# A change to a kernel

A Trainium2 kernel in raw Bass. Each change is traced through the code before it is run; then its result is given, and at the end why.

## The inputs

From the reference program:

~~~python
kernel_name = 'mk_conv_attn_hybrid_d2_conv_nchw256_r4_55dfe7'
~~~

The reference program's inputs, by name, type and shape:

~~~text
x: float32 [32, 64, 56, 56]
L0_conv_weight: float32 [64, 64, 3, 3]
L1_attn_W_q: float32 [64, 32]
L1_attn_W_k: float32 [64, 32]
L1_attn_W_v: float32 [64, 32]
L1_attn_W_o: float32 [32, 64]
L1_attn_b_o: float32 [64]
L1_ffn_Wr: float32 [64, 8]
L1_ffn_br: float32 [8]
L1_ffn_W1: float32 [8, 64, 64]
L1_ffn_b1: float32 [8, 64]
L1_ffn_g1: float32 [8, 64]
L1_ffn_be1: float32 [8, 64]
L1_ffn_m1: float32 [8, 64]
L1_ffn_v1: float32 [8, 64]
L1_ffn_W2: float32 [8, 64, 64]
L1_ffn_b2: float32 [8, 64]
L1_ffn_g2: float32 [8, 64]
L1_ffn_be2: float32 [8, 64]
L1_ffn_m2: float32 [8, 64]
L1_ffn_v2: float32 [8, 64]
L1_ffn_Wo: float32 [8, 64, 64]
L1_ffn_bo: float32 [8, 64]
~~~

## The kernel

This version passes the check below. Parts that the changes do not touch are left out, as marked.

~~~python
import numpy as np
import concourse.bass as bass
from concourse import mybir
from contextlib import ExitStack
F32, F32R = mybir.dt.float32, mybir.dt.float32r
ALU, ACT, AX = mybir.AluOpType, mybir.ActivationFunctionType, mybir.AxisListType
P = 128
C = 64
HW = 56
PAIRS = HW // 2
HALF = PAIRS * HW
S = 2 * HALF
U = 32
HID, EXP = 64, 8
EP = EXP // 2
CH = 4
CW = HALF // CH
CP = PAIRS // CH
QC = 8
QW = HALF // QC
KB = -(-S // P)
SP = KB * P
MC = 7
MW = S // MC
KS = 3 * U
MR = 4
NMR = -(-KB // MR)
AHEAD = 5
PADW = HW + 2
RB = -(-HALF // P)
RW = RB * P
# ... lines 32 to 35 left out
SPLIT = HALF // P
TURNS = [[(slice(0, P), 0, SPLIT), (slice(0, U), SPLIT, SPLIT + 1)],
         [(slice(U, 2 * U), SPLIT, SPLIT + 1), (slice(2 * U, P), SPLIT, SPLIT + 1),
          (slice(0, P), SPLIT + 1, KB - 1), (slice(0, 2 * U), KB - 1, KB)]]
GROUP = 3
ROUNDS = KB // GROUP
TURN = 1
VISIT = TURN * GROUP
BLOCKS = ROUNDS * GROUP
SLOT = QC * BLOCKS
VISITS = SLOT // VISIT
HELD, SUMS = 16, 8
THIRD = 2 * (-(-QW // GROUP))
DVE_LAG = 0
VALUE_AFTER = HELD - VISIT
VISIT_AT, DOOR = 0.0, 1
# ... lines 52 to 54 left out
PREPARE_AT = (0.4, 2.6, 5.3, 7.6, 19.2, 19.9, 25.4, 28.1, 30.6, 32.6, 35.9, 38.6)
# ... lines 56 to 62 left out
    at = n * VISIT + VISIT + VALUE_AFTER + VISIT_AT
# ... lines 64 to 104 left out
        at = PREPARE_AT[n]
# ... lines 106 to 112 left out
    for first, count, start, end, stage in ((0, ahead, BORDER, SLOT - LAST_MAX, "prepare"), (ahead, KB - ahead, 0.5, BORDER - 6, "attend")):
# ... lines 114 to 127 left out
    def __init__(self, slot, use, after, x_use, x_before):
        self.slot, self.use, self.after, self.x_use, self.x_before = slot, use, after, x_use, x_before
# ... lines 130 to 136 left out
    def __init__(self, c):
        self.c, self.parity = c, c % 2
    def count(self, per, n):
        return self.c * per + n
# ... lines 141 to 143 left out
def wait_apart(engine, semaphore, value, passed):
    wait(engine, semaphore, value)
    engine.sem_inc(passed, 1)
ACT_LAG = 0.9
def walk(engine, images, lag, step):
    order = timeline(lag)
    x_total = [0]
    def slot(normalize, prepare, attend, norms):
        stages = {"normalize": normalize, "prepare": prepare, "attend": attend, "norms": norms}
        uses, after, x_uses = {}, {}, {}
        for _, stage, kind, args in order:
# ... lines 155 to 161 left out
        at = attend if attend is not None else norms
        for _, stage, kind, args in order:
            if stages[stage] is not None:
                x_use = x_uses.get((stage, "project", args[:1]) if kind == "divide" else (stage, kind, args))
                place = Place(None if attend is None and norms is None else at, uses.get((kind, args)), after.get((kind, args)),
                              x_use, x_total[0])
                step(stage, kind, stages[stage], place, *args)
        x_total[0] += len(x_uses)
# ... lines 170 to 176 stand in the diff
    with ctx:
        def sb(name, shape, dt=F32):
            return ctx.enter_context(nc.sbuf_tensor(name, shape, dt))
        def sem(name):
            return ctx.enter_context(nc.semaphore(name))
        block, pair = sb("block", [P, P]), sb("pair", [P, P])
        eps5, turned_to = sb("eps5", [P, 1]), sb("turned_to", [P, 1])
        conv_st = sb("conv_st", [P, 4, 3, P], F32R)
        wq_st, wk_st = sb("wq_st", [P, 4, U]), sb("wk_st", [P, 4, U])
        wv_st = sb("wv_st", [P, 2, U])
# ... lines 187 to 193 stand in the diff
        gm, gsq, gvar, gln, gs, gb = (sb(n, [P, 1]) for n in ("gm", "gsq", "gvar", "gln", "gs", "gb"))
        tres, xn = sb("tres", [P, HALF]), sb("xn", [P, HALF])
        sq, rstd = sb("sq", [P, 2, CW]), sb("rstd", [P, 2, CW])
# ... lines 197 to 216 left out
        pb = [ctx.enter_context(nc.psum_tensor(f"bank{j}", [P, 512], F32)) for j in range(8)]
# ... lines 218 to 224 left out
        pad_hi, pad_lo = sem("pad_hi"), sem("pad_lo")
# ... lines 226 to 232 left out
        row_ready = [sem(f"row_ready{r}") for r in range(NMR)]
# ... lines 234 to 245 left out
        with nc.Block() as block1:
            @block1.sync
            def _(sp):
                def load(dst, src):
                    sp.dma_start(dst, src).then_inc(loaded_w, 16)
# ... lines 251 to 265 left out
                def step(stage, kind, im, place, *a):
                    n, par = im.c, im.parity
                    if kind == "fetch":
# ... lines 269 to 275 left out
                        for h in range(2):
                            sp.dma_start(xpk[h * C:(h + 1) * C, :].rearrange("c (r w) -> c r w", w=HW), x_rows[n, h]).then_inc(xpk_loaded, 16)
                    elif kind == "row":
                        r, = a
                        blocks = slice(r * MR, min((r + 1) * MR, KB))
                        n0, n1 = blocks.start * P, min(blocks.stop * P, S)
                        sp.wait_ge(rowmax_ready, im.count(NMR, r + 1))
                        sp.dma_start(row_dram[par, blocks, :].rearrange("b p -> p b"), row_max[:, par, blocks].bitcast(F32),
                                     allow_slow_non_contiguous=True).then_inc(row_bounced, 16)
                        sp.wait_ge(row_bounced, im.count(16 * NMR, 16 * r + 16))
                        sp.dma_start(qs[par][KS:KS + 1, n0:n1].bitcast(F32), row_dram[par:par + 1].rearrange("a b p -> a (b p)")[:, n0:n1]).then_inc(row_ready[r], 16)
                    elif kind == "store":
# ... lines 288 to 293 stand in the diff
                sp.wait_ge(x2_stored, 16 * images)
            @block1.gpsimd
            def _(gp):
# ... lines 297 to 352 left out
            def _(dve):
# ... lines 354 to 373 left out
                def step(stage, kind, im, place, *a):
# ... lines 375 to 405 left out
                    elif stage == "prepare":
# ... lines 407 to 416 left out
                        elif kind == "proj":
# ... lines 418 to 421 left out
                            if n < 2:
                                src = src.rearrange("p (c i) -> p c i", i=QW)
                            dve.wait_ge(part_hi, im.count(4 * CH, 4 * q + n + 1))
                            v.tensor_tensor(dst, src, dst.bitcast(F32), ALU.subtract).then_inc(m_used, 1)
                        elif kind == "values":
                            n, = a
                            dve.wait_ge(v_done, im.count(2, n + 1))
                            for rows, b0, b1 in TURNS[n]:
                                at = (b0 - n * SPLIT) * U
                                last = v.transpose(vs[par][rows, b0:b1, 0:U], xb[rows, at:at + (b1 - b0) * U].rearrange("p (b u) -> p b u", u=U))
# ... lines 432 to 437 stand in the diff
                    elif kind == "divide":
                        c, n = a
                        cols = slice(c * QW, (c + 1) * QW)
                        if n < 2:
                            half = slice(n * QW // 2, (n + 1) * QW // 2)
                            v.reciprocal(rden[:, half], xb[:, QW + half.start:QW + half.stop]).then_inc(divided, 1)
                            return
                        if n == 2:
                            dve.wait_ge(divided, im.count(3 * QC, 3 * c + 2))
                            v.tensor_tensor(xb[:, QW:2 * QW], xb[:, 0:QW], rden[:], ALU.mult).then_inc(divided, 1)
                        else:
                            dve.wait_ge(divided, im.count(3 * QC, 3 * c + 3))
# ... lines 450 to 459 left out
            def _(act):
# ... lines 461 to 463 left out
                def step(stage, kind, im, place, *a):
# ... lines 465 to 481 left out
                    elif stage == "prepare":
# ... lines 483 to 494 left out
                        elif kind == "proj":
                            q, n = a
                            src = m_bank[place.bank()][0:KS, 0:CW]
                            if n < 2:
                                src = src.rearrange("p (c i) -> p c i", i=QW)
                            act.wait_ge(m_done, place.m(place.use + 1))
                            s.activation(proj_cols((qs, ks)[n // 2][par], slice(0, KS), q, n), src, ACT.Copy).then_inc(part_hi, 1)
                    elif kind == "score":
                        c, k = a
                        n = c * KB + k
                        act.wait_ge(s_done, im.count(QC * KB, n + 1))
# ... lines 506 to 511 stand in the diff
                        q, = a
                        if kind == "mean":
                            act.wait_ge(x_used, place.x(place.x_use + 1))
                            s.activation(sq2[:, q % 2, :], piece(xn2, q), ACT.Square).then_inc(sq2_ready, 1)
                        elif kind == "var":
# ... lines 517 to 519 left out
                            s.activation(rstd2[:, q % 2, :], xb[:, 0:CW], ACT.Ln, bias=eps5[:]).then_inc(x_used, 1)
                            act.wait_ge(x_used, place.x(place.x_use + 1))
                            s.activation(rstd2[:, q % 2, :], rstd2[:, q % 2, :], ACT.Exp, scale=-0.5).then_inc(rstd2_ready, 1)
                walk(act, images, ACT_LAG, step)
            @block1.tensor
            def _(pe):
# ... lines 526 to 533 left out
                def step(stage, kind, im, place, *a):
# ... lines 535 to 613 left out
                    elif kind == "values":
# ... lines 615 to 618 left out
                        for j in range(4):
                            blocks = [b for b in range(KB) if n * HALF <= b * P + j * U < (n + 1) * HALF and b * P + j * U < S]
                            at = blocks[0] * P + j * U - n * HALF
                            to = (blocks[0] - n * SPLIT) * U
                            size = len(blocks)
                            moving = turn_view(at, size)
                            last = mm(xb[j * U:(j + 1) * U, to:to + size * U], wv_st[:, n, :], moving, start=True, stop=True)
                        last.then_inc(v_done, 1)
# ... lines 627 to 717 stand in the diff
                links = [0]
                def link(ins):
# ... lines 720 to 933 stand in the diff
def constants():
    n = np.arange(P)
# ... lines 936 to 944 stand in the diff
    nc = bacc.Bacc("TRN2", target_bir_lowering=False, num_devices=1)
    arrays, args = {}, []
    for name, a in [(n, inputs[n]) for n in INPUTS] + list(constants().items()):
        a = np.ascontiguousarray(a)
        arrays[f"in_{name}_dram"] = a
        args.append(nc.dram_tensor(f"in_{name}_dram", a.shape, F32, kind="ExternalInput").ap())
    shape = tuple(inputs["x"].shape)
    out = nc.dram_tensor("out_dram", shape, F32, kind="ExternalOutput").ap()
# ... lines 953 to 955 left out
~~~

## The check

Each version is built for the chip and then run in the instruction-level simulator with its race detector on. The run must end, and the outputs must be finite and agree with the reference within bounds. A version can fail by a data race, a semaphore race, a deadlock, NaN or inf, wrong values, a read of memory that it has not written, or a refusal by the build. The simulator fills memory that was never written with NaN and refuses most reads of bytes that still belong to an earlier tile.

## Change 1, to the kernel above

~~~diff
--- before.py
+++ after.py
@@ -170,7 +170,7 @@
     stage_of = [Image(n) for n in range(images)]
     for n in range(images + 3):
         slot(*(stage_of[n - k] if 0 <= n - k < images else None for k in range(4)))
-def attention_phase(nc, images, x, conv_w, w_q, w_k, w_v, w_o, b_o, ident_in, block_in, pair_in, t2_dram, x2_dram, row_dram, ident, feat):
+def attention_phase(nc, images, x, conv_w, w_q, w_k, w_v, w_o, b_o, ident_in, block_in, pair_in, t2_dram, x2_dram, row_dram, ident, feat, xin, experts):
     x_rows = x.rearrange("i c (r a) w -> i a c r w", a=2)
     x_flat = x.rearrange("i c h w -> i c (h w)")
     ctx = ExitStack()
@@ -187,7 +187,6 @@
         wo_st, den_st = sb("wo_st", [P, C]), sb("den_st", [P, C])
         ones = sb("ones", [P, U])
         bo_col = sb("bo_col", [P, 1])
-        xin = sb("xin", [P, S])
         xpk = sb("xpk", [P, HALF])
         pad = sb("pad", [P, HW + 2, PADW], F32R)
         stats, mv2 = sb("stats", [P, MC, 6]), sb("mv2", [P, 2])
@@ -288,6 +287,10 @@
                         sp.wait_ge(xn2_ready, im.count(CH, CH))
                         sp.dma_start(t2_dram[n].rearrange("a c n -> (a c) n"), t2[:, par, :]).then_inc(t2_stored[par], 16)
                         sp.dma_start(x2_dram[n].rearrange("a c n -> (a c) n"), xn2[:]).then_inc(x2_stored, 16)
+                        if n == images - 2:
+                            sp.wait_ge(pad_hi, images * CH)
+                            sp.wait_ge(pad_lo, images * CH)
+                            experts.load(sp)
                 walk(sp, images, 0.0, step)
                 for j in range(2):
                     sp.wait_ge(t2_stored[j], 16 * images // 2)
@@ -432,6 +435,10 @@
                             last.then_inc(x_used, 1)
                     elif kind == "project":
                         c, = a
+                        if c == QC - 3 and im.c == images - 1:
+                            experts.zero(dve)
+                        if c == QC - 1 and im.c == images - 1:
+                            experts.fold(dve)
                         dve.wait_ge(proj_done, im.count(QC, c + 1))
                         if c == 0 and im.c:
                             wait(dve, t2_stored[par], im.c // 2 * 16)
@@ -506,6 +513,8 @@
                         s.activation(probs[:, held(c, k), :], s_bank[n % 3][:, 0:2 * QW], ACT.Exp, scale=SCALE).then_inc(p_ready, 1)
                     elif kind == "gather":
                         c, = a
+                        if c == QC - 2 and im.c == images - 1:
+                            experts.roots(act)
                         act.wait_ge(o_done, im.count(QC, c + 1))
                         s.activation(osb[:, c % 2, :], o_bank[:, 0:2 * QW], ACT.Copy).then_inc(o_saved, 1)
                     elif stage == "norms" and kind in ("mean", "var"):
@@ -627,91 +636,204 @@
                 walk(pe, images, 0.0, step)
 def rows_of(w):
     return w.rearrange("(e a) h k -> a h e k", a=2)
-def expert_phase(nc, images, w_r, b_r, w1, b1, g1, be1, m1, v1, w2, b2, g2, be2, m2, v2, w3, b3, select_in,
-                 t2_dram, x2_dram, out, ident, feat):
+class Parameters:
+    def __init__(self, nc, sem, spare, w_r, b_r, w1, b1, g1, be1, m1, v1, w2, b2, g2, be2, m2, v2, w3, b3):
+        self.nc = nc
+        self.spare, self.used = spare, 0
+        self.w_r, self.b_r, self.w1, self.w2, self.w3, self.b3, self.g2, self.v2 = w_r, b_r, w1, w2, w3, b3, g2, v2
+        self.firsts = (("b1", b1), ("g1", g1), ("be1", be1), ("m1", m1), ("v1", v1))
+        self.seconds = (("b2", b2), ("g2", g2), ("be2", be2), ("m2", m2), ("v2", v2))
+        self.loaded, self.zeroed, self.logs_ready, self.powers_ready, self.chain, self.ready = (
+            sem(n) for n in ("par_loaded", "par_zeroed", "par_logs", "par_powers", "par_chain", "par_ready"))
+        self.w1f = self.carve(P, EXP * HID).rearrange("p (e h) -> p e h", e=EXP)
+        self.w2f = self.carve(P, EXP * HID).rearrange("p (e h) -> p e h", e=EXP)
+        self.w3f = self.carve(P, EP * C).rearrange("p (e h) -> p e h", e=EP)
+        self.g2row, self.s2row = self.carve(P, EXP * HID), self.carve(P, EXP * HID)
+        self.cols = {n: self.carve(P, 2 * EP) for n, _ in self.firsts}
+        self.cols.update({n: self.carve(P, EP) for n, _ in self.seconds})
+        self.tmp = {n: self.carve(P, 2 * EP if n[-1] == "1" else EP)
+                    for n in ("l1", "r1", "s1", "d1", "p1", "c1", "l2", "r2", "s2", "d2", "p2", "c2", "n2")}
+        self.c2_st = self.carve(P, EP * EXP).rearrange("p (e n) -> p e n", e=EP)
+        self.eps3 = self.carve(P, 1)
+        self.b3f = self.carve(EXP, C)
+        self.wr_sb, self.br_row = self.carve(P, EXP), self.carve(P, EXP)
+    def carve(self, rows, size):
+        at, self.used = self.used, self.used + size
+        return self.spare[0:rows, at:at + size]
+    LOADS = 16 * (2 * 19 + 4)
+    def load(self, sp):
+        def load(dst, src):
+            sp.dma_start(dst, src).then_inc(self.loaded, 16)
+        for h in range(2):
+            rows = slice(h * C, (h + 1) * C)
+            load(self.w1f[rows], self.w1.rearrange("e d h -> d e h"))
+            load(self.w2f[rows], self.w2.rearrange("e h k -> h e k"))
+            load(self.wr_sb[rows], self.w_r)
+            load(self.w3f[rows], rows_of(self.w3)[h])
+            for name, src in self.firsts + self.seconds:
+                sp.dma_start(self.cols[name][rows, 0:EP], src.rearrange("(e a) h -> a h e", a=2)[h], allow_slow_non_contiguous=True).then_inc(self.loaded, 16)
+            for name, src in self.firsts:
+                sp.dma_start(self.cols[name][rows, EP:2 * EP], src.rearrange("(e a) h -> a h e", a=2)[1 - h], allow_slow_non_contiguous=True).then_inc(self.loaded, 16)
+        load(self.b3f, self.b3)
+        load(self.br_row, self.b_r.partition_broadcast(P))
+        load(self.g2row, self.g2.rearrange("e k -> (e k)").partition_broadcast(P))
+        load(self.s2row, self.v2.rearrange("e k -> (e k)").partition_broadcast(P))
+    def roots(self, act):
+        s, tmp, cols = self.nc.scalar, self.tmp, self.cols
+        act.wait_ge(self.loaded, self.LOADS)
+        act.wait_ge(self.zeroed, 2)
+        s.activation(tmp["l1"], cols["v1"], ACT.Ln, bias=self.eps3)
+        s.activation(tmp["l2"], cols["v2"], ACT.Ln, bias=self.eps3)
+        s.activation(self.s2row, self.s2row, ACT.Ln, bias=self.eps3).then_inc(self.logs_ready, 1)
+        act.wait_ge(self.logs_ready, 1)
+        s.activation(tmp["r1"], tmp["l1"], ACT.Exp, scale=-0.5)
+        s.activation(tmp["r2"], tmp["l2"], ACT.Exp, scale=-0.5)
+        s.activation(self.s2row, self.s2row, ACT.Exp, scale=-0.5).then_inc(self.powers_ready, 1)
+    def zero(self, dve):
+        v = self.nc.vector
+        dve.wait_ge(self.loaded, self.LOADS)
+        v.memset(self.c2_st, 0.0).then_inc(self.zeroed, 1)
+        v.memset(self.eps3, 1e-3).then_inc(self.zeroed, 1)
+    def fold(self, dve):
+        v, tmp, cols = self.nc.vector, self.tmp, self.cols
+        links = [0]
+        def link(ins):
+            links[0] += 1
+            ins.then_inc(self.chain, 1)
+            dve.wait_ge(self.chain, links[0])
+        dve.wait_ge(self.zeroed, 2)
+        dve.wait_ge(self.powers_ready, 1)
+        for n in "12":
+            v.tensor_tensor(tmp["s" + n], cols["g" + n], tmp["r" + n], ALU.mult)
+            link(v.tensor_tensor(tmp["d" + n], cols["b" + n], cols["m" + n], ALU.subtract))
+            link(v.tensor_tensor(tmp["p" + n], tmp["d" + n], tmp["s" + n], ALU.mult))
+            link(v.tensor_tensor(tmp["c" + n], tmp["p" + n], cols["be" + n], ALU.add))
+        v.tensor_scalar(tmp["n2"], tmp["c2"], -1.0, None, ALU.mult)
+        link(v.tensor_tensor(self.s2row, self.s2row, self.g2row, ALU.mult))
+        v.tensor_tensor(self.w2f, self.w2f, self.s2row.rearrange("p (e m) -> p e m", e=EXP), ALU.mult)
+        for e in range(EXP):
+            rows = slice((e % 2) * HID, (e % 2 + 1) * HID)
+            last = v.tensor_copy(self.c2_st[rows, e // 2, e:e + 1], tmp["c2"][rows, e // 2:e // 2 + 1])
+        last.then_inc(self.ready, 1)
+class Unit:
+    def __init__(self, n, groups):
+        self.n = n
+        self.e, self.pair = n % EP, n // EP
+        self.p = self.pair % 2
+        self.piece, self.at = self.pair // (2 * groups), self.pair % (2 * groups) * 2
+        self.half, self.r = self.piece // CH, self.piece % CH
+def expert_phase(nc, images, par, t2_dram, x2_dram, gate_dram, out, ident, feat):
     out_rows = out.rearrange("i c (r a) w -> i a c r w", a=2)
     groups = images // 4
+    units = [Unit(n, groups) for n in range(2 * CH * groups * 2 * EP)]
+    pairs = units[::EP]
+    per_piece = len(pairs) // (2 * CH)
+    tmp = par.tmp
     ctx = ExitStack()
     with ctx:
         def sb(name, shape, dt=F32):
             return ctx.enter_context(nc.sbuf_tensor(name, shape, dt))
         def sem(name):
             return ctx.enter_context(nc.semaphore(name))
-        eps3 = sb("eps3", [P, 1])
-        select = sb("select", [EXP, EP, P])
-        w1f = sb("w1f", [P, EXP, HID])
-        w2f = sb("w2f", [P, EXP, HID])
-        w3f = sb("w3f", [P, EP, C])
-        g2row, v2row, r2row, s2row = (sb(n, [P, EXP * HID]) for n in ("g2row", "v2row", "r2row", "s2row"))
-        cols = {n: sb("col_" + n, [P, 2 * EP if n[-1] == "1" else EP]) for n in ("b1", "g1", "be1", "m1", "v1", "b2", "g2", "be2", "m2", "v2")}
-        tmp = {n: sb("tmp_" + n, [P, 2 * EP if n[-1] == "1" else EP])
-               for n in ("l1", "r1", "s1", "d1", "p1", "c1", "l2", "r2", "s2", "d2", "p2", "c2", "n2")}
-        c2_st = sb("c2_st", [P, EP, EXP])
-        b3f, b3w = sb("b3f", [EXP, C]), sb("b3w", [EXP, 2, C])
-        wr_sb, br_row = sb("wr_sb", [P, EXP]), sb("br_row", [P, EXP])
+        b3w = sb("b3w", [EXP, 2, C])
         NB = 2 * RB
         logits, shifted, powers, gates = (sb(n, [P, NB, EXP]) for n in ("logits", "shifted", "powers", "gates"))
         top, total, inverse = sb("top", [P, NB]), sb("total", [P, NB]), sb("inverse", [P, NB])
         gates_t = sb("gates_t", [EXP, 2 * RW])
-        gate_w = sb("gate_w", [P, EP, CW])
-        bias_w = sb("bias_w", [P, CW])
-        xs = sb("xs", [P, 4, CW])
+        gate_w = sb("gate_w", [P, 2, EP, CW])
+        bias_w = sb("bias_w", [P, 2 * CH, CW])
+        xs = sb("xs", [P, 2, 2, CW])
         res = sb("res", [P, 2, CW])
         h1, h2 = sb("h1", [P, 2, 2, CW]), sb("h2", [P, 2, 2, CW])
         fin = sb("fin", [P, 2, CW])
-        pb = [ctx.enter_context(nc.psum_tensor(f"ebank{j}", [P, 2, 512], F32)) for j in range(4)]
-        bank1, bank2, bank3, bank4 = pb
-        a_bank = (bank1, bank4)
-        loaded, filled, cols_ready, row_ready, chain, w_ready = (sem(n) for n in ("loaded2", "filled2", "cols_ready", "rows_ready2", "chain2", "w_ready2"))
-        c2_ready, b3_done, logits_done, shift_ready, powers_ready, gates_ready, turned, turn_saved = (
-            sem(n) for n in ("c2_ready", "b3_done", "logits_done", "shift_ready", "powers_ready", "gates_ready", "turned", "turn_saved"))
-        half_done = sem("half_done")
-        gate_done, gate_saved, gate_passed = sem("gate_done"), sem("gate_saved"), sem("gate_passed")
+        l1_bank = [ctx.enter_context(nc.psum_tensor(f"l1_bank{j}", [P, 512], F32)) for j in range(3)]
+        l2_bank = ctx.enter_context(nc.psum_tensor("l2_bank", [P, 2, 512], F32))
+        even_bank = [ctx.enter_context(nc.psum_tensor(f"even_bank{j}", [P, 512], F32)) for j in range(2)]
+        odd_bank = ctx.enter_context(nc.psum_tensor("odd_bank", [P, 512], F32))
+        chain = sem("chain2")
+        b3_done, logits_done, shift_ready, powers_ready, gates_ready, turned, turn_saved = (
+            sem(n) for n in ("b3_done", "logits_done", "shift_ready", "powers_ready", "gates_ready", "turned", "turn_saved"))
+        b3_ready, gates_stored, gates_loaded, bias_done, bias_saved = (
+            sem(n) for n in ("b3_ready", "gates_stored", "gates_loaded", "bias_done", "bias_saved"))
         xs_loaded, res_loaded = ([sem(f"{n}{p}") for p in range(2)] for n in ("xs_loaded", "res_loaded"))
-        a_done, c_done, res_ready, fin_ready, stored = ([sem(f"{n}{p}") for p in range(2)] for n in ("a_done", "c_done", "res_ready", "fin_ready", "stored"))
-        tile_passed = sem("tile_passed")
-        a_half, h1_ready, b_done, h2_ready = (
-            sem(n) for n in ("a_half", "h1_ready", "b_done", "h2_ready"))
-        TURN_BANKS = -(-NB // 4)
+        xs_used, l3_done, res_ready, odd_used, fin_ready, stored = (
+            [sem(f"{n}{p}") for p in range(2)] for n in ("xs_used", "l3_done", "res_ready", "odd_used", "fin_ready", "stored"))
+        l1_done, h1_ready, l2_done, h2_ready = (sem(n) for n in ("l1_done", "h1_ready", "l2_done", "h2_ready"))
+        def part(dram, q, j):
+            return dram[q.at + j, q.half, :, q.r * CW:(q.r + 1) * CW]
+        def load_pair(sp, q):
+            for j in range(2):
+                sp.dma_start(xs[0:C, q.p, j, :], part(x2_dram, q, j)).then_inc(xs_loaded[q.p], 16)
+                sp.dma_start(xs[C:P, q.p, j, :], part(x2_dram, q, j ^ 1)).then_inc(xs_loaded[q.p], 16)
+        def load_res(sp, q):
+            for h in range(2):
+                sp.dma_start(res[h * C:(h + 1) * C, q.p, :], part(t2_dram, q, h)).then_inc(res_loaded[q.p], 16)
+        def load_gates(sp, piece):
+            at = piece // CH * RW + piece % CH * CW
+            for a in range(2):
+                src = gate_dram.rearrange("(e a) n -> a e n", a=2)[a, :, at:at + CW]
+                sp.dma_start(gate_w[a * HID:(a + 1) * HID, piece % 2, :, :], src.partition_broadcast(HID)).then_inc(gates_loaded, 16)
+        TURNS = -(-NB // 4)
+        turn_bank = even_bank
+        def turn_cols(n):
+            return slice(4 * n * P, min(4 * n + 4, NB) * P)
+        def turns_for(piece):
+            return (piece // CH * RW + piece % CH * CW + CW - 1) // (4 * P) + 1
+        def store(gp, q):
+            gp.wait_ge(fin_ready[q.p], q.pair // 2 + 1)
+            for h in range(2):
+                dst = out_rows[q.at + h, q.half, :, q.r * CP:(q.r + 1) * CP, :]
+                gp.dma_start(dst, fin[h * C:(h + 1) * C, q.p, :].rearrange("c (r w) -> c r w", w=HW)).then_inc(stored[q.p], 16)
         with nc.Block() as block2:
             @block2.sync
             def _(sp):
-                def load(dst, src):
-                    sp.dma_start(dst, src).then_inc(loaded, 16)
-                load(select[:], select_in)
-                for h in range(2):
-                    load(w1f[h * C:(h + 1) * C, :, :], w1.rearrange("e d h -> d e h"))
-                    load(w2f[h * C:(h + 1) * C, :, :], w2.rearrange("e h k -> h e k"))
-                    load(wr_sb[h * C:(h + 1) * C, :], w_r)
-                    load(w3f[h * C:(h + 1) * C, :, :], rows_of(w3)[h])
-                    for name, src in (("b1", b1), ("g1", g1), ("be1", be1), ("m1", m1), ("v1", v1), ("b2", b2), ("g2", g2), ("be2", be2), ("m2", m2), ("v2", v2)):
-                        sp.dma_start(cols[name][h * C:(h + 1) * C, 0:EP], src.rearrange("(e a) h -> a h e", a=2)[h], allow_slow_non_contiguous=True).then_inc(loaded, 16)
-                    for name, src in (("b1", b1), ("g1", g1), ("be1", be1), ("m1", m1), ("v1", v1)):
-                        sp.dma_start(cols[name][h * C:(h + 1) * C, EP:2 * EP], src.rearrange("(e a) h -> a h e", a=2)[1 - h], allow_slow_non_contiguous=True).then_inc(loaded, 16)
-                load(b3f[:], b3)
-                load(br_row[:], b_r.partition_broadcast(P))
-                load(g2row[:], g2.rearrange("e k -> (e k)").partition_broadcast(P))
-                load(v2row[:], v2.rearrange("e k -> (e k)").partition_broadcast(P))
-            LOADS = 16 * (1 + 2 * 19 + 4)
+                for q in pairs[0:2]:
+                    load_pair(sp, q)
+                    load_res(sp, q)
+                for n in range(TURNS):
+                    sp.wait_ge(turn_saved, n + 1)
+                    sp.dma_start(gate_dram[:, turn_cols(n)], gates_t[:, turn_cols(n)]).then_inc(gates_stored, 16)
+                    for piece in range(2):
+                        if turns_for(piece) == n + 1:
+                            sp.wait_ge(gates_stored, 16 * n + 16)
+                            load_gates(sp, piece)
+                sp.wait_ge(gates_stored, 16 * TURNS)
+                for q in pairs[1:]:
+                    before = pairs[(q.n // EP) - 1]
+                    if q.n // EP >= 2:
+                        sp.wait_ge(xs_used[q.p], q.pair // 2)
+                        load_pair(sp, q)
+                    if q.pair % per_piece == 0 and q.piece + 1 < 2 * CH:
+                        sp.wait_ge(h2_ready, q.n)
+                        load_gates(sp, q.piece + 1)
+                    if q.n // EP >= 2:
+                        sp.wait_ge(fin_ready[q.p], q.pair // 2)
+                        load_res(sp, q)
             @block2.gpsimd
             def _(gp):
-                gp.memset(c2_st[:], 0.0).then_inc(filled, 1)
-                gp.memset(eps3[:], 1e-3).then_inc(filled, 1)
+                for q in pairs:
+                    gp.wait_ge(res_loaded[q.p], 32 * (q.pair // 2 + 1))
+                    gp.wait_ge(bias_saved, q.piece + 1)
+                    gp.tensor_tensor(res[:, q.p, :], res[:, q.p, :], bias_w[:, q.piece, :], ALU.add).then_inc(res_ready[q.p], 1)
+                    if q.pair:
+                        store(gp, pairs[q.pair - 1])
+                store(gp, pairs[-1])
+                for p in range(2):
+                    gp.wait_ge(stored[p], 32 * len(pairs) // 2)
             @block2.scalar
             def _(act):
                 s = nc.scalar
-                act.preload_act_table_set("natural_log_exp_and_others")
-                act.wait_ge(loaded, LOADS)
-                act.wait_ge(filled, 2)
-                s.activation(tmp["l1"][:], cols["v1"][:], ACT.Ln, bias=eps3[:])
-                s.activation(tmp["l2"][:], cols["v2"][:], ACT.Ln, bias=eps3[:])
-                s.activation(r2row[:], v2row[:], ACT.Ln, bias=eps3[:]).then_inc(row_ready, 1)
-                act.wait_ge(row_ready, 1)
-                s.activation(tmp["r1"][:], tmp["l1"][:], ACT.Exp, scale=-0.5)
-                s.activation(tmp["r2"][:], tmp["l2"][:], ACT.Exp, scale=-0.5)
-                s.activation(s2row[:], r2row[:], ACT.Exp, scale=-0.5).then_inc(row_ready, 1)
                 act.wait_ge(shift_ready, 1)
                 s.activation(powers[:], shifted[:], ACT.Exp).then_inc(powers_ready, 1)
+                for n in range(2 * CH):
+                    act.wait_ge(bias_done, n + 1)
+                    s.activation(bias_w[:, n, :], l1_bank[n % 3][:, 0:CW], ACT.Copy).then_inc(bias_saved, 1)
+                for u in units:
+                    act.wait_ge(l1_done, u.n + 1)
+                    for j in range(2):
+                        at = j * EP + u.e
+                        s.activation(h1[:, u.n % 2, j, :], l1_bank[(2 * u.n + j) % 3][:, 0:CW], ACT.Relu,
+                                     bias=tmp["c1"][:, at:at + 1], scale=tmp["s1"][:, at:at + 1]).then_inc(h1_ready, 1)
             @block2.vector
             def _(dve):
                 v = nc.vector
@@ -720,214 +842,130 @@
                     links[0] += 1
                     ins.then_inc(chain, 1)
                     dve.wait_ge(chain, links[0])
-                dve.wait_ge(loaded, LOADS)
-                dve.wait_ge(filled, 2)
-                dve.wait_ge(row_ready, 2)
-                for n in "12":
-                    v.tensor_tensor(tmp["s" + n][:], cols["g" + n][:], tmp["r" + n][:], ALU.mult)
-                    link(v.tensor_tensor(tmp["d" + n][:], cols["b" + n][:], cols["m" + n][:], ALU.subtract))
-                    link(v.tensor_tensor(tmp["p" + n][:], tmp["d" + n][:], tmp["s" + n][:], ALU.mult))
-                    link(v.tensor_tensor(tmp["c" + n][:], tmp["p" + n][:], cols["be" + n][:], ALU.add))
-                v.tensor_scalar(tmp["n2"][:], tmp["c2"][:], -1.0, None, ALU.mult)
-                link(v.tensor_tensor(s2row[:], s2row[:], g2row[:], ALU.mult))
-                v.tensor_tensor(w2f[:], w2f[:], s2row[:].rearrange("p (e m) -> p e m", e=EXP), ALU.mult)
-                for e in range(EXP):
-                    rows = slice((e % 2) * HID, (e % 2 + 1) * HID)
-                    last = v.tensor_copy(c2_st[rows, e // 2, e:e + 1], tmp["c2"][rows, e // 2:e // 2 + 1])
-                last.then_inc(c2_ready, 1)
                 dve.wait_ge(b3_done, 1)
-                v.tensor_tensor(b3w[:, 0, :], bank4[0:EXP, 0, 0:C], b3f[:], ALU.add)
-                v.tensor_tensor(b3w[:, 1, :], bank4[0:EXP, 0, 0:C], b3f[:], ALU.add)
+                v.tensor_tensor(b3w[:, 0, :], odd_bank[0:EXP, 0:C], par.b3f, ALU.add)
+                v.tensor_tensor(b3w[:, 1, :], odd_bank[0:EXP, 0:C], par.b3f, ALU.add).then_inc(b3_ready, 1)
                 dve.wait_ge(logits_done, 1)
-                link(v.scalar_tensor_tensor(logits[:], bank4[:, 1, 0:NB * EXP].rearrange("p (b e) -> p b e", e=EXP), 1.0 / images,
-                                            br_row[:].rearrange("p (b e) -> p b e", b=1).broadcast_to([P, NB, EXP]), ALU.mult, ALU.add))
+                for h in range(2):
+                    last = v.scalar_tensor_tensor(logits[:, h * RB:(h + 1) * RB, :], l2_bank[:, h, 0:RB * EXP].rearrange("p (b e) -> p b e", e=EXP), 1.0 / images,
+                                                  par.br_row.rearrange("p (b e) -> p b e", b=1).broadcast_to([P, RB, EXP]), ALU.mult, ALU.add)
+                link(last)
                 link(v.tensor_reduce(top[:], logits[:], AX.X, ALU.max))
                 v.tensor_tensor(shifted[:], logits[:], top[:].rearrange("p (b e) -> p b e", e=1).broadcast_to([P, NB, EXP]), ALU.subtract).then_inc(shift_ready, 1)
                 dve.wait_ge(powers_ready, 1)
                 link(v.tensor_reduce(total[:], powers[:], AX.X, ALU.add))
                 link(v.reciprocal(inverse[:], total[:]))
                 v.tensor_tensor(gates[:], powers[:], inverse[:].rearrange("p (b e) -> p b e", e=1).broadcast_to([P, NB, EXP]), ALU.mult).then_inc(gates_ready, 1)
-                for n in range(TURN_BANKS):
-                    b1_, b0_ = min(4 * n + 4, NB), 4 * n
+                for n in range(TURNS):
+                    cols = turn_cols(n)
                     dve.wait_ge(turned, n + 1)
-                    v.tensor_copy(gates_t[:, b0_ * P:b1_ * P], bank3[0:EXP, n % 2, 0:(b1_ - b0_) * P]).then_inc(turn_saved, 1)
+                    v.tensor_copy(gates_t[:, cols], turn_bank[n % 2][0:EXP, 0:cols.stop - cols.start]).then_inc(turn_saved, 1)
+                def first_half(q):
+                    dve.wait_ge(l3_done[q.p], q.pair // 2 + 1)
+                    dve.wait_ge(res_ready[q.p], q.pair // 2 + 1)
+                    v.tensor_tensor(res[:, q.p, :], odd_bank[:, 0:CW], res[:, q.p, :], ALU.add).then_inc(odd_used[q.p], 1)
+                def second_half(q):
+                    dve.wait_ge(odd_used[q.p], q.pair // 2 + 1)
+                    if q.pair >= 2:
+                        dve.wait_ge(stored[q.p], 32 * (q.pair // 2))
+                    v.tensor_tensor(fin[:, q.p, :], even_bank[q.p][:, 0:CW], res[:, q.p, :], ALU.add).then_inc(fin_ready[q.p], 1)
+                for u in units:
+                    if u.n % (EP * per_piece) == 0:
+                        dve.wait_ge(gates_loaded, 32 * (u.piece + 1))
+                    dve.wait_ge(l2_done, u.n + 1)
+                    v.scalar_tensor_tensor(h2[:, u.n % 2, :, :], l2_bank[:, :, 0:CW], tmp["n2"][:, u.e:u.e + 1],
+                                           gate_w[:, u.piece % 2, u.e:u.e + 1, :].broadcast_to([P, 2, CW]), ALU.max, ALU.mult).then_inc(h2_ready, 1)
+                    if u.pair and u.e == 0:
+                        first_half(pairs[u.pair - 1])
+                    if u.pair and u.e == 1:
+                        second_half(pairs[u.pair - 1])
+                first_half(pairs[-1])
+                second_half(pairs[-1])
             @block2.tensor
             def _(pe):
                 mm = nc.tensor.matmul
-                pe.wait_ge(c2_ready, 1)
+                pe.wait_ge(par.ready, 1)
                 for e in range(EP):
-                    last = mm(bank4[0:EXP, 0, 0:C], c2_st[:, e, :], w3f[:, e, :], start=e == 0, stop=e == EP - 1)
+                    last = mm(odd_bank[0:EXP, 0:C], par.c2_st[:, e, :], par.w3f[:, e, :], start=e == 0, stop=e == EP - 1)
                 last.then_inc(b3_done, 1)
-                for b in range(NB):
-                    if b == RB:
-                        last.then_inc(half_done, 1)
-                        pe.wait_ge(half_done, 1)
-                    rows = slice(b // RB * C, (b // RB + 1) * C)
-                    at = b % RB * P
-                    last = mm(bank4[:, 1, b * EXP:(b + 1) * EXP], feat[rows, at:at + P], wr_sb[rows, :], start=True, stop=True)
+                for b in range(RB):
+                    for h in range(2):
+                        rows = slice(h * C, (h + 1) * C)
+                        last = mm(l2_bank[:, h, b * EXP:(b + 1) * EXP], feat[rows, b * P:(b + 1) * P], par.wr_sb[rows], start=True, stop=True)
                 last.then_inc(logits_done, 1)
                 pe.wait_ge(gates_ready, 1)
-                for n in range(TURN_BANKS):
+                for n in range(TURNS):
                     if n >= 2:
                         pe.wait_ge(turn_saved, n - 1)
                     for b in range(4 * n, min(4 * n + 4, NB)):
-                        last = mm(bank3[0:EXP, n % 2, b % 4 * P:(b % 4 + 1) * P], gates[:, b, :], ident[:], start=True, stop=True)
+                        last = mm(turn_bank[n % 2][0:EXP, b % 4 * P:(b % 4 + 1) * P], gates[:, b, :], ident[:], start=True, stop=True)
                     last.then_inc(turned, 1)
-        class Turn:
-            def __init__(self, half, r, g=0):
-                self.half, self.r, self.g = half, r, g
-            def count(self, per, n):
-                return self.half * (CH * groups * per) + self.r * (groups * per) + self.g * per + n
-            def block_count(self, per, n):
-                return self.half * (CH * per) + self.r * per + n
-        def turns(engine, prologue, body, drain=None):
-            with engine.Fori(0, 2) as half:
-                with engine.Fori(0, CH) as r:
-                    if prologue is not None:
-                        prologue(Turn(half, r))
-                    body(Turn(half, r, 0), False)
-                    with engine.Fori(1, groups) as g:
-                        body(Turn(half, r, g), True)
-                    if drain is not None:
-                        drain(Turn(half, r, groups))
-        def part(dram, turn, j):
-            return dram[bass.ds(turn.g * 4 + j, 1), bass.ds(turn.half, 1), :, bass.ds(turn.r * CW, CW)].rearrange("i a c n -> (i a c) n")
-        with nc.Block() as block3:
-            @block3.sync
-            def _(sp):
-                def body(turn, _):
-                    for p in range(2):
-                        sp.wait_ge(a_done[p], turn.count(1, 0))
-                        for j in (2 * p, 2 * p + 1):
-                            sp.dma_start(xs[0:C, j, :], part(x2_dram, turn, j)).then_inc(xs_loaded[p], 16)
-                            sp.dma_start(xs[C:P, j, :], part(x2_dram, turn, j ^ 1)).then_inc(xs_loaded[p], 16)
-                    for p in range(2):
-                        sp.wait_ge(fin_ready[p], turn.count(1, 0))
-                        for h in range(2):
-                            sp.dma_start(res[h * C:(h + 1) * C, p, :], part(t2_dram, turn, 2 * p + h)).then_inc(res_loaded[p], 16)
-                turns(sp, None, body)
-            @block3.gpsimd
-            def _(gp):
-                def body(turn, _):
-                    for p in range(2):
-                        gp.wait_ge(res_loaded[p], turn.count(32, 32))
-                        if p == 0:
-                            gp.wait_ge(gate_saved, turn.block_count(EP + 1, EP + 1))
-                        gp.tensor_tensor(res[:, p, :], res[:, p, :], bias_w[:], ALU.add).then_inc(res_ready[p], 1)
-                    for p in range(2):
-                        gp.wait_ge(fin_ready[p], turn.count(1, 1))
-                        for h in range(2):
-                            dst = out_rows[bass.ds(turn.g * 4 + 2 * p + h, 1), bass.ds(turn.half, 1), :, bass.ds(turn.r * CP, CP), :]
-                            gp.dma_start(dst.rearrange("i a c r w -> (i a c) r w"), fin[h * C:(h + 1) * C, p, :].rearrange("c (r w) -> c r w", w=HW)).then_inc(stored[p], 16)
-                turns(gp, None, body)
-                for p in range(2):
-                    gp.wait_ge(stored[p], 16 * 2 * 2 * CH * groups)
-            @block3.scalar
-            def _(act):
-                s = nc.scalar
-                def prologue(turn):
-                    act.wait_ge(fin_ready[1], turn.block_count(groups, 0))
-                    act.wait_ge(res_ready[1], turn.block_count(groups, 0))
-                    for e in range(EP + 1):
-                        act.wait_ge(gate_done, turn.block_count(EP + 1, e + 1))
-                        s.activation(gate_w[:, e, :] if e < EP else bias_w[:], bank4[:, e % 2, 0:CW], ACT.Copy).then_inc(gate_saved, 1)
-                def body(turn, _):
-                    for n in range(2 * EP):
-                        act.wait_ge(a_half, turn.count(2 * EP, n + 1))
-                        e = n % EP
-                        for j in range(2):
-                            at = j * EP + e
-                            last = s.activation(h1[:, n % 2, j, :], a_bank[n % 2][:, j, 0:CW], ACT.Relu, bias=tmp["c1"][:, at:at + 1], scale=tmp["s1"][:, at:at + 1])
-                        last.then_inc(h1_ready, 1)
-                turns(act, prologue, body)
-            @block3.vector
-            def _(dve):
-                v = nc.vector
-                def body(turn, carried):
-                    for n in range(2 * EP):
-                        e = n % EP
-                        if n == 0:
-                            dve.wait_ge(gate_saved, turn.block_count(EP + 1, EP))
-                        dve.wait_ge(b_done, turn.count(2 * EP, n + 1))
-                        v.scalar_tensor_tensor(h2[:, n % 2, :, :], bank2[:, :, 0:CW], tmp["n2"][:, e:e + 1],
-                                               gate_w[:, e:e + 1, :].broadcast_to([P, 2, CW]), ALU.max, ALU.mult).then_inc(h2_ready, 1)
-                        if n == 0 and carried:
-                            finish(turn, -1)
-                        if n == EP:
-                            finish(turn, 0)
-                def finish(turn, p):
-                    now, p = turn.count(1, p + 1 if p == 0 else 0), p % 2
-                    dve.wait_ge(c_done[p], now)
-                    dve.wait_ge(res_ready[p], now)
-                    dve.wait_ge(stored[p], now * 32 - 32)
-                    v.tensor_tensor(fin[:, p, :], bank3[:, p, 0:CW], res[:, p, :], ALU.add).then_inc(fin_ready[p], 1)
-                def drain(turn):
-                    finish(turn, -1)
-                turns(dve, None, body, drain)
-            @block3.tensor
-            def _(pe):
-                mm = nc.tensor.matmul
-                def prologue(turn):
-                    for e in range(EP + 1):
-                        wait_apart(pe, gate_saved, turn.block_count(EP + 1, max(e - 1, 0)), gate_passed)
-                        weights = select[:, e, :] if e < EP else b3w[:].rearrange("e a c -> e (a c)")
-                        mm(bank4[:, e % 2, 0:CW], weights, gates_t[:, bass.ds(turn.half * RW + turn.r * CW, CW)], start=True, stop=True).then_inc(gate_done, 1)
-                def layer1(turn, n):
-                    p, e = n // EP, n % EP
-                    if e == 0:
-                        pe.wait_ge(xs_loaded[p], turn.count(64, 64))
-                    wait_apart(pe, h1_ready, turn.count(2 * EP, max(n - 1, 0)), tile_passed)
-                    bank = a_bank[n % 2]
+                pe.wait_ge(b3_ready, 1)
+                for n in range(2 * CH):
+                    at = n // CH * RW + n % CH * CW
+                    pe.wait_ge(turn_saved, turns_for(n))
+                    if n >= 3:
+                        pe.wait_ge(bias_saved, n - 2)
+                    mm(l1_bank[n % 3][:, 0:CW], b3w[:].rearrange("e a c -> e (a c)"), gates_t[:, at:at + CW], start=True, stop=True).then_inc(bias_done, 1)
+                pe.wait_ge(bias_saved, 2 * CH)
+                def layer1(u):
+                    if u.e == 0:
+                        pe.wait_ge(xs_loaded[u.p], 64 * (u.pair // 2 + 1))
+                    if u.n:
+                        pe.wait_ge(h1_ready, 2 * u.n - 1)
                     for half, rows in enumerate((slice(0, C), slice(C, P))):
-                        for out, of, side in ((rows, e * 2, 0), (slice(C - half * C, P - half * C), e * 2 + 1, 1)):
-                            last = mm(bank[out, half, 0:CW], w1f[rows, of, :], xs[rows, 2 * p + side, :], start=True, stop=True)
-                    last.then_inc(a_half, 1)
-                def layer2(turn, n):
-                    if n >= 0:
-                        pe.wait_ge(h2_ready, turn.count(2 * EP, n))
-                    else:
-                        pe.wait_ge(h2_ready, turn.count(2 * EP, -1))
-                    wait_apart(pe, h1_ready, turn.count(2 * EP, n + 1), tile_passed)
+                        bank = l1_bank[(2 * u.n + half) % 3]
+                        for out_rows_, of, side in ((rows, u.e * 2, 0), (slice(C - half * C, P - half * C), u.e * 2 + 1, 1)):
+                            last = mm(bank[out_rows_, 0:CW], par.w1f[rows, of, :], xs[rows, u.p, side, :], start=True, stop=True)
+                    last.then_inc(l1_done, 1)
+                def layer2(u):
+                    if u.n:
+                        pe.wait_ge(h2_ready, u.n)
+                    pe.wait_ge(h1_ready, 2 * u.n + 2)
                     for half, rows in enumerate((slice(0, C), slice(C, P))):
                         for side in range(2):
                             which = side ^ half
-                            out = slice(which * C, (which + 1) * C)
-                            last = mm(bank2[out, half, 0:CW], w2f[rows, n % EP * 2 + which, :], h1[rows, n % 2, side, :], start=True, stop=True)
-                            if half + side == 0 and n % EP == EP - 1:
-                                last.then_inc(a_done[n // EP % 2], 1)
-                    last.then_inc(b_done, 1)
-                def layer3(turn, n):
-                    p, e = n // EP % 2, n % EP
-                    if e == 0:
-                        pe.wait_ge(fin_ready[p], turn.count(1, 0))
-                    pe.wait_ge(h2_ready, turn.count(2 * EP, n + 1))
-                    for j in range(2):
-                        last = mm(bank3[j * C:(j + 1) * C, p, 0:CW], w3f[:, e, :], h2[:, n % 2, j, :], start=e == 0, stop=e == EP - 1)
-                    if e == EP - 1:
-                        last.then_inc(c_done[p], 1)
-                def body(turn, carried):
-                    for n in range(2 * EP):
-                        if n == 1 and not carried:
-                            pe.wait_ge(gate_saved, turn.block_count(EP + 1, EP + 1))
-                        layer1(turn, n)
-                        if n >= 1 or carried:
-                            layer2(turn, n - 1)
-                        if n >= 2 or carried:
-                            layer3(turn, n - 2)
-                def drain(turn):
-                    layer2(turn, -1)
-                    layer3(turn, -2)
-                    layer3(turn, -1)
-                turns(pe, prologue, body, drain)
+                            to = slice(which * C, (which + 1) * C)
+                            last = mm(l2_bank[to, half, 0:CW], par.w2f[rows, u.e * 2 + which, :], h1[rows, u.n % 2, side, :], start=True, stop=True)
+                            if half + side == 0 and u.e == EP - 1:
+                                last.then_inc(xs_used[u.p], 1)
+                    last.then_inc(l2_done, 1)
+                def layer3(u):
+                    if u.e == 0 and u.pair >= 2:
+                        pe.wait_ge(fin_ready[u.p], u.pair // 2)
+                    if u.e == 0 and u.pair:
+                        pe.wait_ge(odd_used[1 - u.p], (u.pair + 1) // 2)
+                    pe.wait_ge(h2_ready, u.n + 1)
+                    for rows, bank in ((slice(0, C), even_bank[u.p]), (slice(C, P), odd_bank)):
+                        for j in range(2):
+                            last = mm(bank[j * C:(j + 1) * C, 0:CW], par.w3f[rows, u.e, :], h2[rows, u.n % 2, j, :], start=u.e == 0, stop=u.e == EP - 1)
+                    if u.e == EP - 1:
+                        last.then_inc(l3_done[u.p], 1)
+                for u in units:
+                    layer1(u)
+                    if u.n >= 1:
+                        layer2(units[u.n - 1])
+                    if u.n >= 2:
+                        layer3(units[u.n - 2])
+                layer2(units[-1])
+                layer3(units[-2])
+                layer3(units[-1])
 def build(nc, images, x, conv_w, w_q, w_k, w_v, w_o, b_o, w_r, b_r, w1, b1, g1, be1, m1, v1,
-          w2, b2, g2, be2, m2, v2, w3, b3, ident_in, block_in, pair_in, select_in, out):
+          w2, b2, g2, be2, m2, v2, w3, b3, ident_in, block_in, pair_in, out):
     t2_dram = nc.dram_tensor("t2_dram", (images, 2, C, HALF), F32).ap()
     x2_dram = nc.dram_tensor("x2_dram", (images, 2, C, HALF), F32).ap()
     row_dram = nc.dram_tensor("row_dram", (2, NMR * MR, P), F32).ap()
-    with nc.sbuf_tensor("ident", [P, P], F32) as ident, nc.sbuf_tensor("feat", [P, RW], F32) as feat:
-        attention_phase(nc, images, x, conv_w, w_q, w_k, w_v, w_o, b_o, ident_in, block_in, pair_in, t2_dram, x2_dram, row_dram, ident, feat)
-        expert_phase(nc, images, w_r, b_r, w1, b1, g1, be1, m1, v1, w2, b2, g2, be2, m2, v2, w3, b3, select_in,
-                     t2_dram, x2_dram, out, ident, feat)
+    gate_dram = nc.dram_tensor("gate_dram", (EXP, 2 * RW), F32).ap()
+    ctx = ExitStack()
+    with ctx:
+        def sem(name):
+            return ctx.enter_context(nc.semaphore(name))
+        ident = ctx.enter_context(nc.sbuf_tensor("ident", [P, P], F32))
+        feat = ctx.enter_context(nc.sbuf_tensor("feat", [P, RW], F32))
+        xin = ctx.enter_context(nc.sbuf_tensor("xin", [P, S], F32))
+        par = Parameters(nc, sem, xin, w_r, b_r, w1, b1, g1, be1, m1, v1, w2, b2, g2, be2, m2, v2, w3, b3)
+        attention_phase(nc, images, x, conv_w, w_q, w_k, w_v, w_o, b_o, ident_in, block_in, pair_in, t2_dram, x2_dram, row_dram, ident, feat, xin, par)
+        expert_phase(nc, images, par, t2_dram, x2_dram, gate_dram, out, ident, feat)
 INPUTS = ["x", "L0_conv_weight", "L1_attn_W_q", "L1_attn_W_k", "L1_attn_W_v", "L1_attn_W_o", "L1_attn_b_o", "L1_ffn_Wr", "L1_ffn_br",
           "L1_ffn_W1", "L1_ffn_b1", "L1_ffn_g1", "L1_ffn_be1", "L1_ffn_m1", "L1_ffn_v1",
           "L1_ffn_W2", "L1_ffn_b2", "L1_ffn_g2", "L1_ffn_be2", "L1_ffn_m2", "L1_ffn_v2", "L1_ffn_Wo", "L1_ffn_bo"]
@@ -936,9 +974,7 @@
     ident = np.eye(P, dtype=np.float32)
     block = (n[:, None] // C == n[None, :] // C).astype(np.float32) / C
     pair = (n[:, None] // 2 == n[None, :] // 2).astype(np.float32) / 2
-    expert = 2 * np.arange(EP)[:, None] + n[None, :] // HID
-    select = (np.arange(EXP)[:, None, None] == expert[None]).astype(np.float32)
-    return {"ident": ident, "block": block, "pair": pair, "select": select}
+    return {"ident": ident, "block": block, "pair": pair}
 def kernel(**inputs):
     import concourse.bacc as bacc
     from concourse.bass_utils import run_bass_kernel_spmd
~~~

### Trace

1. Hunks in order.
- `attention_phase` takes `xin` and `experts`; `xin` moves out to `build`.
- SP "store": at `n == images - 2`, waits on `pad_hi`/`pad_lo`, then `experts.load`.
- DVE "project": `zero` at c=5 and `fold` at c=7 of the last image. ACT "gather": `roots` at c=6.
- `Parameters` carves weights and scratch from `xin`; `Unit` is static numbering.
- The expert phase is one block: `gate_dram`, double `gate_w`, eight `bias_w` pieces, `l1_bank` x3, `l2_bank` (2 banks), `even_bank` x2, `odd_bank`; semaphores `gates_stored`, `gates_loaded`, `xs_used`, `odd_used`, `bias_saved` and more.
- `select` is dropped; loops over units are unrolled.

2. Space in `xin`. S = 3136 columns. Carved: 512+512+256+512+512 = 2304; cols 5*8+5*4 = 60; tmp 6*8+7*4 = 76; then 32+1+64+8+8 = 113. The total is 2553, so it fits. PSUM: 3+2+2+1 = 8 banks, exactly all.

3. Do the weights overwrite live image data? Load happens after `pad_hi` and `pad_lo` reach `images * CH`, the count of all pads of the last image. In slot images+1 the last image is in attend, two slots after its normalize, so the waits can be met. Whether any other reader of `xin` exists is in left-out lines.

4. Can `zero` block the store that feeds it? DVE waits for `loaded` = 16*42 = 672. The load issues 2*(4+10+5)+4 = 42 DMAs, which matches. SP reaches them after `xn2_ready` of image images-2, in the same slot. Whether that norm work precedes project c=5 on DVE depends on `timeline`, left out; nothing printed shows a cycle.

5. Parameter arithmetic. `zero` writes `c2_st` and `eps3`, `zeroed` becomes 2, and `roots` waits for 2. Ln in place on `s2row`, then `logs_ready` 1, then Exp, then `powers_ready`. `fold` waits for that. Its `link` calls order d, p, c and `s2row`; `ready` is on the last copy. PE waits `par.ready`. This is closed.

6. Prologue on PE. Logits write `l2_bank[:, h, ...]` with row tile h, so the two row tiles use different banks, 13*8 = 104 columns each. The Trainium skill's PSUM page warns of row tiles sharing a bank; they do not here. TURNS = 7, and turn n waits `turn_saved` n-1 for its bank. Bias piece 4 starts at 1664 and ends at 2055, so `turns_for(4)` = 5; piece 7 ends at 3231, giving 7. Bias bank n%3 waits `bias_saved` n-2, which covers piece n-3. PE waits for 8 before layer 1.

7. Layer 1 banks. Unit n uses (2n)%3 and (2n+1)%3. The latter was read by activation j=0 of unit n-1, whose increment makes `h1_ready` 2n-1; the former by j=1 of unit n-2. The wait `2 * u.n - 1` covers both. For u=1: banks 2 and 0, wait 1, bank 0 read. This holds.

8. Layers 2 and 3. `l2_bank` half follows the row tile; `h2_ready >= u.n` frees it. Layer 3 puts rows 0:64 in `even_bank[p]` and rows 64:128 in `odd_bank`. Pair 1 waits `odd_used[0]` >= 1, pair 2 `odd_used[1]` >= 1, pair 3 `odd_used[0]` >= 2. Could pair 1 lock up? Iteration 5 issues layer2(4), then layer3(3); DVE does h2(4), then `first_half(0)`, and iteration 6 then finds `odd_used`. No cycle.

9. Input tiles. For pair 2 SP waits `xs_used[0]` >= 1. That increment comes from layer 2 of unit 3, after PE itself passed `xs_loaded[0]` >= 64. So only one load per parity is outstanding when its wait runs. `res_loaded[p]` is gated alike by `fin_ready[p]`. `stored[p]` for pair 2 waits 32, and the next store of that parity needs the later `fin_ready`. All closed.

10. Gate store. Before each early gate load SP waits `gates_stored` >= 16n+16, with exactly n+1 stores issued, so no surplus increment exists.

11. Gate load. Each `load_gates` issues two DMAs with `.then_inc(gates_loaded, 16)`, 32 per piece. In the TURNS loop, n=0 issues piece 0 (`turns_for(0)` = 1) and n=1 issues piece 1 (783//512+1 = 2). Is anything between them waiting for piece 0 to land? SP waits only `turn_saved` 2 and `gates_stored` 32, both about stores. So up to 64 may be coming when DVE runs `dve.wait_ge(gates_loaded, 32 * (u.piece + 1))` with value 32.

12. Can piece 1 fill that count? The Trainium skill's DMA page says completion is not FIFO per issuing engine, and that two DMAs in flight on one semaphore can pass a wait early. Piece 0's second DMA may be unfinished while piece 1's increments supply the missing 16. DVE then reads `gate_w[:, 0, ...]` not yet written. DVE's chain has no other wait on that load: `turned` and `l2_done` come from PE, which never waits on `gates_loaded`.

13. Later pieces. With groups = 1, pair 2 is piece 1 and q.n = 8: SP waits `h2_ready` 8, then loads piece 2. That proves units 0..7 done, which only used the wait for 32. Slot reuse itself is safe, since `h2_ready` 8 ends all reads of slot 0.

14. Weighing. Banks, layouts and unit counts close. The semaphore `gates_loaded` is shared by two pieces in flight on every schedule, and its wait can be met by increments of different DMAs; the consequent early read is the same fault seen through memory. Since the ambiguity is in the wait, a semaphore race is the likeliest first report. An unseen order in `timeline` leaves a smaller chance of a hang. The forecast is a failure by semaphore race.

Verdict before the run: it fails with a semaphore race (chance of passing: 22 in 100).

### Result

The version failed with a semaphore race.

~~~text
SemaphoreRace: SP (I-89745) increments semaphore 172:gates_loaded from 32 to 48 and is not ordered after DVE (I-93145)'s wait for it >= 32, which can be met by SP (I-89740) (incremented it to 16), SP (I-89741) (incremented it to 32) and also by SP (I-89741) (incremented it to 32) and this update: on hardware the wait may pass after either.
~~~

## Trying a fix

Steps 11 and 12 found this. In the message, I-89740 and I-89741 supply 16 and 32, likely piece 0's two DMAs; I-89745's 32 to 48 is then piece 1's. A repair can separate those pieces; a `gates_loaded` semaphore per `gate_w` slot does, and also mends step 13's repeat for groups = 1.

~~~diff
--- before.py
+++ after.py
@@ -754,7 +754,7 @@
         b3_done, logits_done, shift_ready, powers_ready, gates_ready, turned, turn_saved = (
             sem(n) for n in ("b3_done", "logits_done", "shift_ready", "powers_ready", "gates_ready", "turned", "turn_saved"))
-        b3_ready, gates_stored, gates_loaded, bias_done, bias_saved = (
-            sem(n) for n in ("b3_ready", "gates_stored", "gates_loaded", "bias_done", "bias_saved"))
-        xs_loaded, res_loaded = ([sem(f"{n}{p}") for p in range(2)] for n in ("xs_loaded", "res_loaded"))
+        b3_ready, gates_stored, bias_done, bias_saved = (
+            sem(n) for n in ("b3_ready", "gates_stored", "bias_done", "bias_saved"))
+        xs_loaded, res_loaded, gates_loaded = ([sem(f"{n}{p}") for p in range(2)] for n in ("xs_loaded", "res_loaded", "gates_loaded"))
         xs_used, l3_done, res_ready, odd_used, fin_ready, stored = (
             [sem(f"{n}{p}") for p in range(2)] for n in ("xs_used", "l3_done", "res_ready", "odd_used", "fin_ready", "stored"))
@@ -773,5 +773,5 @@
             for a in range(2):
                 src = gate_dram.rearrange("(e a) n -> a e n", a=2)[a, :, at:at + CW]
-                sp.dma_start(gate_w[a * HID:(a + 1) * HID, piece % 2, :, :], src.partition_broadcast(HID)).then_inc(gates_loaded, 16)
+                sp.dma_start(gate_w[a * HID:(a + 1) * HID, piece % 2, :, :], src.partition_broadcast(HID)).then_inc(gates_loaded[piece % 2], 16)
         TURNS = -(-NB // 4)
         turn_bank = even_bank
@@ -872,5 +872,5 @@
                 for u in units:
                     if u.n % (EP * per_piece) == 0:
-                        dve.wait_ge(gates_loaded, 32 * (u.piece + 1))
+                        dve.wait_ge(gates_loaded[u.piece % 2], 32 * (u.piece // 2 + 1))
                     dve.wait_ge(l2_done, u.n + 1)
                     v.scalar_tensor_tensor(h2[:, u.n % 2, :, :], l2_bank[:, :, 0:CW], tmp["n2"][:, u.e:u.e + 1],
~~~

Each slot now counts 32 per piece: 32, 64, 96, 128. The next load of a slot follows SP's wait on `h2_ready`, which DVE raises after the slot's earlier wait, so its increments are ordered after that wait. One more semaphore is needed, within the 256 on the core, of which some are reserved. The other double-buffered loads already have a semaphore per parity. A later fault hidden by this stop, such as wrong values, remains the main risk. Chance of passing: 85 in 100.

The patched version passed the check.

The run confirms that one `gates_loaded` semaphore per `gate_w` slot removes the race, and the check met no second fault; the patched version was not run on a chip. It cures the fault and keeps both early gate loads. The forecast's "other double-buffered loads already have a semaphore per parity" is true of `xs` and `res`, but not of the row loads into `qs[par]`, which count on one `row_ready` per `r`. The code settles whose increments the message names: only `load_gates` raises `gates_loaded`, and SP calls it for piece 0 at `n` = 0 and for piece 1 at `n` = 1, so 16 and 32 are piece 0's and 48 is piece 1's.

## Why change 1 failed

The Trainium skill's DMA page supplies the rule: completion is not FIFO per issuing engine, and each in-flight slot needs its own semaphore. Before the change ACT wrote `gate_w` from `bank4` and counted `gate_saved`, so no DMA completion was involved.

A chip would be exposed too: the DMA page reports stale data observed on trn2 from two DMAs in flight on one semaphore. This kernel on a chip was not run.

The trace in hindsight. The forecast was right. Steps 11 and 12 decided it and hold. Step 12 imagined the second DMA of piece 0 missing; the message's mix lacks the first, and the mechanism is the same. In step 14, "in flight on every schedule" is too strong: nothing prevents the overlap, but piece 0 may also land first. Steps 3 and 4 rested on left-out lines, and step 13 took groups = 1. The patched version keeps the `xin` carving and the load points, so those two doubts produced no failure in the check.

To carry over. When a change prefetches into several slots by DMA, check whether the load of the next slot is ordered after the consumer's wait for the current one, or after the increments that this wait counts. If it is ordered after neither, a shared counting semaphore does not identify which load landed.
